# A change to a kernel

A Trainium2 kernel in raw Bass. Each change is traced through the code before it is run; then its result is given, and at the end why.

## The inputs

From the reference program:

~~~python
kernel_name = 'mk_vit_tower_cls_d1_tok_img768_r4_edfae6'
~~~

The reference program's inputs, by name, type and shape:

~~~text
x: float32 [16, 96, 96, 3]
cls_tok: float32 [1, 1, 192]
L0_tok_W: float32 [768, 192]
L0_tok_b: float32 [192]
L0_tok_pos_emb: float32 [36, 192]
L0_attn_w_attn: float32 [192, 576]
L0_attn_b_attn: float32 [576]
L0_attn_w_proj: float32 [192, 192]
L0_attn_b_proj: float32 [192]
L0_attn_w_mem: float32 [192, 384]
L0_attn_b_mem: float32 [384]
L0_attn_w_alpha: float32 [384, 192]
L0_attn_b_alpha: float32 [192]
L0_attn_memory_features: float32 [1, 100, 192]
L0_ffn_v_w: float32 [192]
L0_ffn_v_b: float32 []
L0_ffn_gate_w: float32 [192, 8]
L0_ffn_gate_b: float32 [8]
L0_ffn_w1: float32 [8, 192, 768]
L0_ffn_b1: float32 [8, 768]
L0_ffn_w2: float32 [8, 768, 192]
L0_ffn_b2: float32 [8, 192]
L0_ffn_out_w: float32 [2, 192]
L0_ffn_out_b: float32 [192]
L0_ffn_bk_scale: float32 [192]
~~~

## The kernel

This version passes the check below. Parts that the changes do not touch are left out, as marked.

~~~python
from contextlib import ExitStack
import concourse.bass as bass
from concourse import mybir
ALU = mybir.AluOpType
ACT = mybir.ActivationFunctionType
F32 = mybir.dt.float32
U32 = mybir.dt.uint32
I32 = mybir.dt.int32
BF16 = mybir.dt.bfloat16
AX_X = mybir.AxisListType.X
P = 128
# ... lines 12 to 38 stand in the diff
    FM = F // P
    U = B // 2
    with ExitStack() as ctx:
        def sb(name, shape, dt=F32):
            return ctx.enter_context(nc.sbuf_tensor(name, shape, dt))
        def sem(name):
            return ctx.enter_context(nc.semaphore(name))
        ps = ctx.enter_context(nc.psum_tensor("ps", [P, 8, 512], F32))
# ... lines 47 to 49 left out
        for name, width in CONSTS:
            named[name] = (at, at + width)
            at += width
        cst = sb("cst", [P, at])
        def const(name, rows=P):
            return cst[0:rows, named[name][0]:named[name][1]]
# ... lines 56 to 69 stand in the diff
        mv = sb("mv", [P, T, 2])
        eps = sb("eps", [P, T])
        half = sb("half", [P, T])
        rstd = sb("rstd", [P, T])
        xT = sb("xT", [P, 2, N])
        XR = B * 2 * S
        xrf = sb("xr", [P, 2 * XR + P])
        xr = xrf[:, 0:2 * XR].rearrange("p (m b r s) -> p m b r s", m=2, b=B, r=2)
        wsb = sb("wsb", [P, 16 * D + 2 * E + 2])
        wcol = [0]
        def weights(halves, n):
            c = wcol[0]
            wcol[0] += halves * n
            return wsb[:, c:c + halves * n].rearrange("p (a n) -> p a n", a=halves)
        wm = weights(2, 2 * D)
        wa = weights(2, 3 * D)
        wal = weights(4, D)
        wp = weights(2, D)
        gv = weights(2, E)
        vw = weights(2, 1)
        q = sb("q", [P, 2, N + 64])
        mid = sb("mid", [P, 2 * HH * N])
        kd = mid[:, :].rearrange("p (m j n) -> p m j n", m=2, j=HH)
        xg = mid[:, 0:NB * DS].rearrange("p (b n) -> p b n", b=NB)
        mf = sb("mf", [M, D])
        mT = sb("mT", [P, 2, M])
        mkd = sb("mkd", [P, 2, HH, M])
        mvz = sb("mvz", [P, NH, 32])
        NE_ = 4
        Eb = sb("Eb", [P, NE_, 512])
# ... lines 100 to 105 left out
        aT = sb("aT", [P, 2, N])
        a1T = sb("a1T", [P, 2, N])
        th = sb("th", [H, 2, 2, P])
        df = sb("df", [H, 2, 2, P])
        fT = sb("fT", [P, 2, N])
        lg = sb("lg", [P, T, E])
        m8 = sb("m8", [P, T, 8])
        i8 = sb("i8", [P, T, 8], U32)
# ... lines 114 to 118 left out
        ohs = sb("ohs", [P, T, E], BF16)
        trib = sb("trib", [P, P], BF16)
        oneb = sb("oneb", [P, P], BF16)
# ... lines 122 to 137 left out
        zero = sb("zero", [P, DS])
        comb = sb("comb", [P, 2, T, E])
        vrow = sb("vrow", [1, N])
        vrev = sb("vrev", [1, N])
        ar = sb("ar", [2 * B, S])
        asg = sb("asg", [2 * B, S])
        dre = sb("dre", [2 * B, S, 2])
        dsq = sb("dsq", [2 * B, 2])
        dn = sb("dn", [2 * B, 1])
        dri = sb("dri", [2 * B, 1])
        one32 = sb("one32", [2 * B, 1])
        bw = sb("bw", [B, S, 2])
        z = sb("z", [B, S, 2])
        zz = sb("zz", [B, S, 2])
        zn = sb("zn", [B, S])
        zr = sb("zr", [B, S])
        ft = sb("ft", [B, 2, S])
        R = E + 3
        feats = sb("feats", [R, N])
        ow = sb("ow", [R, D])
        bk = sb("bk", [R, D])
        W1 = early[:, 0:NW * 2 * F].rearrange("p (w a f) -> p w a f", w=NW, a=2)
        W2 = early[:, NW * 2 * F:NW * 2 * F + NW * FM * D].rearrange("p (w m n) -> p w m n", w=NW, m=FM)
        XT = sb("XT", [P, 2, 2, P])
# ... lines 162 to 168 stand in the diff
        xs_rows = xs_dram.rearrange("b p n -> (b p) n")
        sums = nc.dram_tensor("sums", [1 + N + P, D], F32).ap()
# ... lines 171 to 200 stand in the diff
        s_ag = sem("mean_and_variance")
        s_ve = sem("variance_plus_eps")
        s_rstd = sem("rstd_ready")
        s_xn = sem("tokens_normalised")
        s_xt = sem("tokens_transposed")
        s_xtc_a = sem("tokens_copied_by_act")
# ... lines 207 to 224 left out
        s_oc = {kind: sem(f"heads_copied_{kind}") for kind in ("self", "mem")}
# ... lines 226 to 248 left out
        s_w1 = [sem(f"hidden_weights_landed{i}") for i in range(NW)]
        s_w2 = [sem(f"output_weights_landed{i}") for i in range(NW)]
# ... lines 251 to 272 left out
        UNITS = []
# ... lines 274 to 279 left out
        for kind, _, _ in UNITS:
# ... lines 281 to 283 left out
        assert sum(1 for kind, _, _ in UNITS if kind == "mem") == 3 * T
# ... lines 285 to 289 left out
        LAST_UNIT = [max(i for i in range(NU) if UNITS[i][:1] + UNITS[i][1:2] == ("mem", t)
                         or i in SELF and 2 * S * UNITS[i][1] < P * t + ROWS[t]) for t in range(T)]
# ... lines 292 to 313 left out
        PAIRS = [-(-(P * t + ROWS[t]) // (2 * S)) for t in range(T)]
        def last_probs(i):
            return act_use["probs", i, 1 if UNITS[i][0] == "self" else 0]
        GROUPS = ((range(0, 3), slice(0, 3 * P)), (range(3, T), slice(3 * P, N)))
# ... lines 318 to 323 left out
        def repeated(m, a):
            b = slice(a * B // 2, (a + 1) * B // 2)
            return xr[:, m, b, :, :], xT[:, m, :].rearrange("p (b s) -> p b s", b=B)[:, b, None, :].broadcast_to([P, B // 2, 2, S])
        def unit_shape(i):
            kind, a, _ = UNITS[i]
            return (P, NH, S) if kind == "self" else (ROWS[a], 4, M)
# ... lines 330 to 336 stand in the diff
            m = ROWS[t]
            n = slice(P * t, P * t + m)
            eng.wait_ge(s_oc["self"], PAIRS[t])
            eng.wait_ge(s_oc["mem"], t + 1)
            eng.tensor_tensor(df[:, t % 2, :, 0:m], aT[0:H, :, n], a1T[0:H, :, n], ALU.subtract).then_inc(s_df, 1)
            eng.tensor_tensor(fT[0:H, :, n], aT[0:H, :, n], a1T[0:H, :, n], ALU.add).then_inc(s_df, 1)
        def blend(eng, t):
            m = ROWS[t]
            n = slice(P * t, P * t + m)
            eng.wait_ge(s_abr, act_use["blend", t] + 1)
            eng.wait_ge(s_df, 2 * t + 2)
            eng.tensor_tensor(df[:, t % 2, :, 0:m], th[:, t % 2, :, 0:m], df[:, t % 2, :, 0:m], ALU.mult).then_inc(s_fu, 1)
            eng.wait_ge(s_fu, t + 1)
# ... lines 350 to 379 stand in the diff
            sp.wait_ge(s_set, filled("bk"))
            sp.dma_start(bk[E:R, :], bk_scale.rearrange("(a n) -> a n", a=1).broadcast_to([3, D])).then_inc(s_ow, 16)
            def load_w1(b):
                w = b % NW
                e = nc.sync.value_load(ebi[0:1, b:b + 1], min_val=0, max_val=E - 1)
                if b >= NW:
                    sp.wait_ge(s_h1, 2 * (b - NW + 1))
                sp.dma_start(W1[0:H, w, :, :], w1[bass.DynSlice(e, 1)].rearrange("e (a p) f -> p (e a) f", p=H)).then_inc(s_w1[w], 16)
                sp.dma_start(W1[H:H + 1, w, 1, :], b1[bass.DynSlice(e, 1)]).then_inc(s_w1[w], 16)
            def load_w2(b):
                w = b % NW
                e = nc.sync.value_load(ebi[0:1, b:b + 1], min_val=0, max_val=E - 1)
                if b >= NW:
                    sp.wait_ge(s_y, b - NW + 1)
                sp.dma_start(W2[:, w, :, :], w2[bass.DynSlice(e, 1)].rearrange("e (m p) n -> p (e m) n", p=P)).then_inc(s_w2[w], 16)
            def load_tokens(b):
                r = nc.sync.value_load(row_i[0:1, b:b + 1], min_val=0, max_val=T * E)
                if b >= 4:
                    sp.wait_ge(s_xg[b % 4], 16 * (b // 4))
                sp.dma_start(xg[:, b, :], xs_dram[bass.DynSlice(r, 1)].rearrange("b p n -> p (b n)")).then_inc(s_xg[b % 4], 16)
            for t in range(T):
                sp.wait_ge(s_dbr, dve_use["proj", t] + 1)
                sp.dma_start(sums[1 + P * t:1 + P * t + ROWS[t], :], h[0:ROWS[t], t, :]).then_inc(s_res, 16)
            sp.wait_ge(s_eb, 1)
            sp.wait_ge(s_w1z, 1)
            load_w1(0)
            sp.wait_ge(s_brow, 1)
            sp.wait_ge(s_sct, 16 * 2 * T)
# ... lines 408 to 414 left out
            for b in range(3, NB):
# ... lines 416 to 418 left out
                if b == 12:
                    sp.wait_ge(s_side, 16 * len(SIDE))
                    sp.dma_start(acc[:, 0:T - 1, :], side[1:1 + P * (T - 1), :].rearrange("(t p) n -> p t n", p=P)).then_inc(s_sld, 16)
                    sp.dma_start(acc[0:ROWS[T - 1], T - 1, :], side[1 + P * (T - 1):1 + N, :]).then_inc(s_sld, 16)
            load_w2(NB - 1)
            sp.wait_ge(s_add, 16 * (NB - len(SIDE)))
            sp.wait_ge(s_acc, 32)
            sp.dma_start(out.rearrange("b s d -> (b s) d"), sums[1:1 + N, :]).then_inc(s_out, 16)
            sp.wait_ge(s_out, 16)
        @block.gpsimd
# ... lines 429 to 447 stand in the diff
            fill(q[:, :, N:N + 64], 0.0)
            fill(xrf[:, 2 * XR:2 * XR + P], 0.0)
            fill(Eb[:, :, 4 * M:], 0.0)
            fill(bk[:, :], 1.0)
            fill(one32[:, :], 1.0)
            fill(lg[:, :, :], 0.0)
            fill(m8[:, :, :], 0.0)
            fill(i8[:, :, :], 0)
            fill(ohs[:, :, :], 0.0)
            fill(oneb[:, :], 1.0)
            def rstd_of(t0, t1, n):
                pool.wait_ge(s_ag, t1 if n < len(GROUPS) else T + t1)
                pool.tensor_tensor(rstd[:, t0:t1], mv[:, t0:t1, 1], eps[:, t0:t1], ALU.add).then_inc(s_ve, 1)
                pool.wait_ge(s_ve, n + 1)
                pool.tensor_tensor(rstd[:, t0:t1], rstd[:, t0:t1], half[:, t0:t1], ALU.pow).then_inc(s_rstd, 1)
            for g, (tiles, _) in enumerate(GROUPS):
                rstd_of(tiles[0], tiles[-1] + 1, g)
            pool.wait_ge(s_rstd, len(GROUPS))
            for rows in (aT, a1T, fT, XT):
                fill(rows[H:P], 2.0 if rows is fT else 1.0)
            pool.wait_ge(s_set, filled("XT"))
            fill(feats[:, :], 1.0)
            fill(zero[:, :], 0.0)
            pool.wait_ge(s_set, filled("zero"))
            pool.dma_start(xs_rows.rearrange("(p b) n -> p b n", p=P), zero[:, None, :].broadcast_to([P, T * E + 1, DS])).then_inc(s_zs, 16)
            pool.dma_start(sums[1 + N:, :], zero[:, 0:D]).then_inc(s_dr, 16)
            pool.dma_start(side[1:1 + P * T, :].rearrange("(p t) n -> p t n", t=T), zero[:, None, 0:D].broadcast_to([P, T, D])).then_inc(s_dr, 16)
            pool.dma_start(side[1 + P * T:, :], zero[0:N + P - P * T, 0:D]).then_inc(s_dr, 16)
            pool.tensor_copy(xk[:, :, :, D], const("token")[:, None, :].broadcast_to([P, 2, T])).then_inc(s_id, 1)
# ... lines 477 to 479 left out
            def divide(i):
                m, nh, w = unit_shape(i)
                pool.wait_ge(s_ri, i + 1)
                e = unit_tile(Eb[:, i % NE_, :], i)
                pool.tensor_tensor(e, e, rs[0:m, i % NE_, 0:nh, None].broadcast_to([m, nh, w]), ALU.mult).then_inc(s_pr, 1)
            def scatter(t, k):
# ... lines 486 to 490 left out
                pool.indirect_dma_start(out=xs_rows, out_offset=bass.IndirectOffsetOnAxis(ap=sli[0:ROWS[t], t, k:k + 1], axis=0),
                                        in_=xk[0:ROWS[t], k, t, :], in_offset=None).then_inc(s_sct, 16)
# ... lines 493 to 508 left out
            for r, v in enumerate((vrow, vrev)):
                pool.dma_start(ar[B * r:B * r + B, :], v[:, :].rearrange("p (b s) -> p b s", b=B)).then_inc(s_ar, 16)
            def added(b):
                return len([a for a in range(b) if (a in SIDE) == (b in SIDE)])
            def add_blocks(b0, b1_):
                for b in range(b0, b1_):
# ... lines 515 to 519 left out
                    pool.indirect_dma_start(out=to, out_offset=bass.IndirectOffsetOnAxis(ap=slot_row[:, b:b + 1], axis=0),
                                            in_=ysb[:, b % 3, :], in_offset=None, compute_op=ALU.add).then_inc(s_to, 16)
# ... lines 522 to 525 left out
            pool.dma_start(bw[:, :, :], dre[B:2 * B, :, :]).then_inc(s_bwd, 16)
            pool.wait_ge(s_z, 1)
            for r in range(2):
                pool.dma_start(feats[E + r:E + r + 1, :].rearrange("p (b s) -> p b s", b=B), ft[:, r, :]).then_inc(s_fe, 16)
            add_blocks(9, 12)
            pool.wait_ge(s_ba, T)
            pool.wait_ge(s_add, 16 * added(12))
            pool.dma_start(sums[1:1 + P * (T - 1), :].rearrange("(t p) n -> p t n", p=P), acc[:, 0:T - 1, :], accum_op=ALU.add).then_inc(s_acc, 16)
            pool.dma_start(sums[1 + P * (T - 1):1 + N, :], acc[0:ROWS[T - 1], T - 1, :], accum_op=ALU.add).then_inc(s_acc, 16)
            pool.wait_ge(s_acc, 32)
# ... lines 536 to 547 stand in the diff
                act.activation(xT[0:H, 1, n], group_bank(g, 1), ACT.Copy).then_inc(s_xtc_a, 1)
            act.wait_ge(s_mt, 1)
            act.wait_ge(s_set, filled("mT"))
            act.activation(mT[0:H, :, :], ps[0:H, 0, 0:256].rearrange("p (a m) -> p a m", a=2)[:, :, 0:M], ACT.Copy).then_inc(s_mtc, 1)
            for a in range(2):
                n = token_half(a)
                act.wait_ge(s_k, 2 * a + 1)
                for j in range(HH):
                    act.activation(kd[:, 0, j, n], ps[:, QK_BANK[a][0], 0:N2], ACT.Copy, scale=headmask[:, j:j + 1]).then_inc(s_kc_a, 1)
                for m in range(2):
                    act.wait_ge(s_q, 2 * a + m + 1)
                    act.activation(q[:, m, n], ps[:, QK_BANK[a][2 + m], 0:N2], ACT.Copy).then_inc(s_qc, 1)
                act.wait_ge(s_xtc_v, a + 1)
                act.activation(*repeated(0, a), ACT.Copy).then_inc(s_xr_a, 1)
                if a == 0:
                    act.wait_ge(s_mkv, 1)
                    for j in range(HH):
                        act.activation(mkd[:, :, j, :], ps[:, 2, 0:256].rearrange("p (a m) -> p a m", a=2)[:, :, 0:M], ACT.Copy,
                                       scale=headmask[:, j:j + 1]).then_inc(s_mkc, 1)
            def exps(i):
                act.wait_ge(s_dbr, dve_use["scores", i] + 1)
                e = unit_tile(Eb[:, i % NE_, :], i)
                act.activation(e, e, ACT.Exp).then_inc(s_exp, 1)
            def copy_probs(i):
                kind, a, g = UNITS[i]
                for r in range(2 if kind == "self" else 1):
# ... lines 574 to 579 left out
                    if kind == "self":
                        act.activation(PTs[:, k % NPT, 0:3 * P], bank[:, 0:3 * P], ACT.Copy).then_inc(s_abr, 1)
                    else:
                        m = ROWS[a]
                        act.activation(PTs[:, k % NPT, :].rearrange("p (c m) -> p c m", c=4)[:, :, 0:m],
                                       bank.rearrange("p (c m) -> p c m", c=4)[:, :, 0:m], ACT.Copy).then_inc(s_abr, 1)
            def halves_bank(u, m):
                return ps[0:H, ACT_BANK[u % 3], 0:2 * P].rearrange("p (a m) -> p a m", a=2)[:, :, 0:m]
            def copy_heads(i):
                kind, a, g = UNITS[i]
                o = ps[0:H, O_BANK, O_COL[kind]:O_COL[kind] + 256].rearrange("p (a m) -> p a m", a=2)
                if kind == "self":
                    w = 2 * S
                    act.wait_ge(s_o, i + 1)
                    act.activation(aT[0:H, :, w * a:w * a + w], o[:, :, 0:w], ACT.Copy).then_inc(s_oc[kind], 1)
                elif g == 2:
                    m = ROWS[a]
                    act.wait_ge(s_o, i + 1)
                    act.activation(a1T[0:H, :, P * a:P * a + m], o[:, :, 0:m], ACT.Copy).then_inc(s_oc[kind], 1)
            def tanh(t):
# ... lines 600 to 603 left out
                act.activation(th[:, t % 2, :, 0:ROWS[t]], halves_bank(u, ROWS[t]), ACT.Tanh, scale=0.5).then_inc(s_abr, 1)
            def copy_tokens(t):
                m = ROWS[t]
                u = act_use["turn", t]
                act.wait_ge(s_abf, u + 1)
                act.activation(xT[0:H, :, P * t:P * t + m], halves_bank(u, m), ACT.Copy).then_inc(s_abr, 1)
                act.activation(xk[0:m, 1, t, 0:D], xk[0:m, 0, t, 0:D], ACT.Copy)
# ... lines 611 to 629 left out
            for b in range(NB):
                act.wait_ge(s_bt, b + 1)
                act.wait_ge(s_set, filled("XT"))
                act.activation(XT[0:H, b % 2, :, :], ps[0:H, 6 + b % 2, 0:256].rearrange("p (a m) -> p a m", a=2), ACT.Copy).then_inc(s_btc, 1)
# ... lines 634 to 638 left out
                                   ACT.Gelu_apprx_tanh).then_inc(s_ge, 1)
        @block.vector
        def _(dve):
            dve.memset(wsb[H:P, :], 0.0).then_inc(s_wz, 1)
            step = {s_sv: 0, s_lgz: 0, s_tk: 0}
            def link(ins, s=s_sv):
# ... lines 645 to 659 stand in the diff
                dve.wait_ge(s_st, T * n + t + 1)
                dve.bn_aggr(mv[0:m, t, :], st6[0:m, t, :]).then_inc(s_ag, 1)
            def normalise_group(g):
                dve.wait_ge(s_rstd, g + 1)
                for t in GROUPS[g][0]:
                    m = ROWS[t]
# ... lines 666 to 674 stand in the diff
                    normalise_group(0)
            def copy_group(g):
                tiles, n = GROUPS[g]
                dve.wait_ge(s_xt, tiles[-1] + 1)
                dve.tensor_copy(xT[0:H, 0, n], group_bank(g, 0)).then_inc(s_xtc_v, 1)
            dve.wait_ge(s_set, filled("xT"))
# ... lines 681 to 683 left out
            for a in range(2):
# ... lines 685 to 690 left out
                if a == 0:
                    dve.wait_ge(s_mkv, 2)
                    dve.wait_ge(s_set, filled("mvz"))
                    mvv = ps[0:M, 0, 0:D].rearrange("p (j a d) -> p j a d", a=2, d=DH)
                    for a in range(2):
                        dve.tensor_copy(mvz[0:M, a::2, DH * a:DH * a + DH], mvv[:, :, a, :]).then_inc(s_mvc, 1)
# ... lines 697 to 701 left out
            def shift(i):
# ... lines 703 to 707 left out
                dve.tensor_tensor(unit_tile(Eb[:, i % NE_, :], i), unit_tile(ps[:, DVE_BANK[u % 3], :], i),
                                  mx[0:m, i % NE_, 0:nh, None].broadcast_to([m, nh, w]), ALU.subtract).then_inc(s_dbr, 1)
            def sums(i):
                m, nh, w = unit_shape(i)
                dve.wait_ge(s_exp, i + 1)
                dve.tensor_reduce(sm[0:m, i % NE_, 0:nh], unit_tile(Eb[:, i % NE_, :], i), AX_X, ALU.add).then_inc(s_sum, 1)
# ... lines 714 to 717 left out
            def mask_values(i):
# ... lines 719 to 722 left out
                dve.tensor_tensor(vbd[:, u % 2, :, :], ps[:, V_BANK, 0:2 * D].rearrange("p (a n) -> p a n", a=2),
                                  vmask[:, None, :].broadcast_to([P, 2, D]), ALU.mult).then_inc(s_vc, 1)
            def project(t):
# ... lines 726 to 728 left out
                dve.scalar_tensor_tensor(out=h[0:m, t, :], in0=ps[0:m, DVE_BANK[u % 3], 0:D], scalar=0.5, in1=h[0:m, t, :],
                                         op0=ALU.mult, op1=ALU.add).then_inc(s_dbr, 1)
                dve.wait_ge(s_dbr, u + 1)
                moments(1, t)
            def normalise(t):
                m = ROWS[t]
                dve.wait_ge(s_rstd, len(GROUPS) + t + 1)
                dve.tensor_scalar(xk[0:m, 0, t, 0:D], h[0:m, t, :], mv[0:m, t, 0:1], rstd[0:m, t:t + 1], ALU.subtract, ALU.mult).then_inc(s_xn, 1)
            def choose(t):
# ... lines 738 to 740 left out
                dve.tensor_copy(lg[0:m, t, :], ps[0:m, DVE_BANK[u % 3], 0:E]).then_inc(s_dbr, 1)
# ... lines 742 to 744 left out
                dve.tensor_tensor(g1[:, t:t + 1], m8[:, t, 1:2], m8[:, t, 0:1], ALU.subtract).then_inc(s_g1, 1)
# ... lines 746 to 748 left out
                dve.tensor_tensor(ohs[:, t, :], oh[:, 0, t, :], oh[:, 1, t, :], ALU.add).then_inc(s_oh, 1)
            def place(t):
# ... lines 751 to 765 left out
                dve.tensor_tensor(xk[:, 1, t, D + 1:D + 2], g2[:, t:t + 1], xk[:, 0, t, D + 1:D + 2], ALU.mult).then_inc(s_xk, 1)
            dve.tensor_copy(trib[:, :], const("before"))
            dve.wait_ge(s_set, len(FILLS))
# ... lines 769 to 797 left out
            route(dve.tensor_tensor(cmp8[:, :, :], nblk[:, None, :].broadcast_to([P, E, E]), const("through").rearrange("p (a e) -> p a e", a=E), ALU.mult))
# ... lines 799 to 809 left out
            dve.tensor_copy(vrev[:, :].rearrange("p (b s) -> p b s", b=B), vrow[:, :].rearrange("p (b s) -> p b s", b=B)[:, :, ::-1]).then_inc(s_vrc, 1)
            for k in range(2):
                route(dve.tensor_tensor(comb[:, k, :, :], oh[:, k, :, :], xk[:, k, :, D + 1:D + 2].broadcast_to([P, T, E]), ALU.mult))
            dve.tensor_tensor(comb[:, 0, :, :], comb[:, 0, :, :], comb[:, 1, :, :], ALU.add).then_inc(s_cb, 1)
            def copy_block(b):
                if b % 4 == 0:
# ... lines 816 to 820 left out
                    dve.tensor_tensor(slot_row[:, n], xg[:, n, D], slot_dummy[:, n], ALU.add).then_inc(s_row, 1)
# ... lines 822 to 827 left out
            dve.wait_ge(s_set, filled("feats"))
            dve.tensor_copy(feats[0:E, :], psf[0:E, 4 * 512:4 * 512 + N]).then_inc(s_ctc, 1)
            dve.wait_ge(s_ar, 32)
            link(dve.tensor_scalar(ar[:, :], ar[:, :], -2.0, None, ALU.add))
            link(dve.tensor_tensor(asg[:, :], ar[:, :], const("alternate", 2 * B), ALU.mult))
            dve.tensor_copy(dre[:, 0, 1:2], one32[:, :])
            link(dve.tensor_copy(dre[:, 0, 0:1], asg[:, 0:1]))
            for n in range(1, S):
# ... lines 836 to 838 left out
                link(dve.tensor_reduce(dn[:, :], dsq[:, :], AX_X, ALU.add))
                link(dve.reciprocal(dri[:, :], dn[:, :]))
                dve.tensor_scalar(dre[:, n, 0:1], dre[:, n - 1, 0:1], dri[:, 0:1], asg[:, n:n + 1], ALU.mult, ALU.add)
                link(dve.tensor_scalar(dre[:, n, 1:2], dre[:, n - 1, 1:2], dri[:, 0:1], 1.0, ALU.mult, ALU.add))
            dve.tensor_tensor(dre[:, :, 0], dre[:, :, 0], const("alternate", 2 * B), ALU.mult).then_inc(s_sn, 1)
            dve.wait_ge(s_bwd, 16)
            rev = bw[:, ::-1, :]
            link(dve.tensor_tensor(z[:, :, :], dre[0:B, :, :], rev, ALU.add))
            link(dve.tensor_tensor(z[:, :, 0], z[:, :, 0], ar[0:B, :], ALU.subtract))
            link(dve.tensor_scalar(z[:, :, 1], z[:, :, 1], -1.0, None, ALU.add))
            link(dve.tensor_tensor(zz[:, :, :], z[:, :, :], z[:, :, :], ALU.mult))
            link(dve.tensor_reduce(zn[:, :], zz[:, :, :], AX_X, ALU.add))
            link(dve.reciprocal(zr[:, :], zn[:, :]))
            link(dve.tensor_tensor(ft[:, :, :], z[:, :, :].rearrange("p s c -> p c s"), zr[:, None, :].broadcast_to([B, 2, S]), ALU.mult))
            dve.tensor_scalar(ft[:, :, :], ft[:, :, :], -10.0, 10.0, ALU.max, ALU.min).then_inc(s_z, 1)
            dve.wait_ge(s_ow, 64)
            dve.tensor_tensor(ow[:, :], ow[:, :], bk[:, :], ALU.mult).then_inc(s_owb, 1)
            for b in range(9, NB):
                if b == 12:
                    for t in range(T):
                        m = ROWS[t]
                        dve.wait_ge(s_sp, t + 1)
                        dve.wait_ge(s_sld, 32)
                        dve.tensor_tensor(acc[0:m, t, :], ps[0:m, 6 + t % 2, 256:256 + D], acc[0:m, t, :], ALU.add).then_inc(s_ba, 1)
                copy_block(b)
        @block.tensor
        def _(pe):
# ... lines 866 to 899 stand in the diff
                for m in range(2):
                    o = ps[:, 2, 128 * m:128 * m + M]
                    pe.matmul(o, wm[:, 0, H * m:H * m + P], mT[:, 0, :], start=True, stop=False)
                    ins = pe.matmul(o, wm[:, 1, H * m:H * m + P], mT[:, 1, :], start=False, stop=True)
                ins.then_inc(s_mkv, 1)
                pe.matmul(ps[0:M, 0, 0:D], mT[:, 0, :], wm[:, 0, D:2 * D], start=True, stop=False)
                pe.matmul(ps[0:M, 0, 0:D], mT[:, 1, :], wm[:, 1, D:2 * D], start=False, stop=True).then_inc(s_mkv, 1)
            for g, (tiles, _) in enumerate(GROUPS):
                for t in tiles:
                    m = ROWS[t]
                    c = P * (t - tiles[0])
                    pe.wait_ge(s_xn, t + 1)
# ... lines 912 to 918 stand in the diff
            ins.then_inc(s_mt, 1)
            pe.wait_ge(s_wat, 32)
            pe.wait_ge(s_h, T)
            for a in range(2):
                if a == 1:
                    memory_products()
                pe.wait_ge(s_xtc_a, a + 1)
                pe.wait_ge(s_xtc_v, a + 1)
                for b, col in enumerate((D, D + H, 0, H)):
# ... lines 928 to 931 left out
                    pe.matmul(o, wa[:, 0, col:col + P], xT[:, 0, token_half(a)], start=True, stop=False)
                    pe.matmul(o, wa[:, 1, col:col + P], xT[:, 1, token_half(a)], start=False, stop=True).then_inc(s_k if b < 2 else s_q, 1)
# ... lines 934 to 946 left out
            def scores(i):
                kind, a, g = UNITS[i]
                s = dve_bank(dve_use["scores", i])
                if kind == "self":
                    for r in range(2):
                        n0 = (2 * a + r) * S
                        for m in range(2):
                            ins = pe.matmul(s[64 * r:64 * r + 64, HH * S * m:HH * S * (m + 1)], q[:, m, n0:n0 + 64],
                                            kd[:, m, :, n0:n0 + S], start=True, stop=True)
                else:
                    rows = ROWS[a]
                    for m, h0, h1, c0_ in (((0, 0, 4, 0),), ((0, 4, 6, 0), (1, 0, 2, 2 * M)), ((1, 2, 6, 0),))[g]:
                        ins = pe.matmul(s[0:rows, c0_:c0_ + (h1 - h0) * M], q[:, m, P * a:P * a + rows], mkd[:, m, h0:h1, :],
                                        start=True, stop=True)
                ins.then_inc(s_dbf, 1)
            def values(i):
# ... lines 963 to 965 left out
                for r in range(2):
                    o = ps[:, V_BANK, D * r:D * (r + 1)]
                    c = (2 * u + r) * 2 * S
                    pe.matmul(o, xrf[:, c:c + P], wa[:, 0, 2 * D:3 * D], start=True, stop=False)
                    ins = pe.matmul(o, xrf[:, XR + c:XR + c + P], wa[:, 1, 2 * D:3 * D], start=False, stop=True)
                ins.then_inc(s_v, 1)
            def transposes(i):
                kind, a, g = UNITS[i]
                e = Eb[:, i % NE_, :]
                pe.wait_ge(s_pr, i + 1)
                for r in range(2 if kind == "self" else 1):
                    o = act_bank(act_use["probs", i, r])
                    if kind == "self":
                        for c in range(3):
                            h0 = 2 * (3 * r + c) * S
                            ins = pe.transpose(o[:, P * c:P * c + P], e[:, h0:h0 + P], ident)
                    else:
                        m = ROWS[a]
                        for c in range(4):
                            ins = pe.transpose(o[:, P * c:P * c + m], e[0:m, c * M:c * M + P], ident[0:m, 0:m])
                    ins.then_inc(s_abf, 1)
            def heads(i):
                kind, a, g = UNITS[i]
                o = ps[:, O_BANK, O_COL[kind]:O_COL[kind] + 256]
# ... lines 990 to 993 left out
                if kind == "self":
                    pe.wait_ge(s_abr, last_probs(i) + 1)
                    pe.wait_ge(s_vc, a + 1)
                    for c in range(6):
                        pt = PTs[:, (PT0[i] + c // 3) % NPT, P * (c % 3):P * (c % 3) + P]
                        for r in range(2):
                            c0_ = (c // 3) * P + r * S
                            ins = pe.matmul(o[32 * (c % 3):32 * (c % 3) + 32, c0_:c0_ + S], vbd[:, a % 2, r, 32 * c:32 * c + 32],
                                            pt[:, 64 * r:64 * r + S], start=True, stop=True)
                else:
                    pe.wait_ge(s_abr, last_probs(i) + 1)
                    m = ROWS[a]
                    pt = PTs[:, PT0[i] % NPT, :]
                    for c in range(4):
                        j = 2 * g + c // 2
                        ins = pe.matmul(o[32 * (j % 3):32 * (j % 3) + 32, (j // 3) * P:(j // 3) * P + m], mvz[:, 4 * g + c, :],
                                        pt[:, P * c:P * c + m], start=(c % 2 == 0), stop=(c % 2 == 1))
                ins.then_inc(s_o, 1)
            def blend(t):
# ... lines 1013 to 1019 stand in the diff
                    c = slice(H * a, H * a + H)
                    z = o[0:H, P * a:P * a + m]
                    for k, (w, x_) in enumerate(((0, aT[:, 0, n]), (1, aT[:, 1, n]), (2, a1T[:, 0, n]), (3, a1T[:, 1, n]))):
                        ins = pe.matmul(z, wal[:, w, c], x_, start=(k == 0), stop=(k == 3))
                ins.then_inc(s_abf, 1)
            def project_tile(t):
                m = ROWS[t]
# ... lines 1027 to 1029 left out
                pe.matmul(o, fT[:, 0, n], wp[:, 0, :], start=True, stop=False)
                pe.matmul(o, fT[:, 1, n], wp[:, 1, :], start=False, stop=True).then_inc(s_dbf, 1)
            def turn(t):
                m = ROWS[t]
                o = act_bank(act_use["turn", t])
                pe.wait_ge(s_xn, T + t + 1)
                pe.transpose(o[0:H, 0:m], xk[0:m, 0, t, 0:H], ident[0:m, 0:m])
                pe.transpose(o[0:H, P:P + m], xk[0:m, 0, t, H:D], ident[0:m, 0:m]).then_inc(s_abf, 1)
            def gate(t):
# ... lines 1039 to 1045 stand in the diff
            def rank(t):
                o = dve_bank(dve_use["rank", t])
                pe.wait_ge(s_oh, t + 1)
                ins = pe.matmul(o[:, 0:E], trib[:, :], ohs[:, t, :], start=True, stop=(t == 0))
                for r in range(t):
                    ins = pe.matmul(o[:, 0:E], oneb[:, :], ohs[:, r, :], start=False, stop=(r == t - 1))
                if t == T - 1:
                    for r in range(T):
                        ins = pe.matmul(o[:, E:2 * E], oneb[:, :], ohs[:, r, :], start=(r == 0), stop=(r == T - 1))
# ... lines 1055 to 1077 left out
            for a in range(2):
                n = slice(a * N2, (a + 1) * N2)
                pe.matmul(ps[0:1, 4 + a, 0:N2], vw[:, 0, :], xT[:, 0, n], start=True, stop=False)
                ins = pe.matmul(ps[0:1, 4 + a, 0:N2], vw[:, 1, :], xT[:, 1, n], start=False, stop=True)
            ins.then_inc(s_vr, 1)
            pe.wait_ge(s_abr, len(act_use))
            for _ in range(4):
                pe.matmul(ps[:, 2, 0:3 * P], ident, cst[:, 0:3 * P], start=True, stop=True)
# ... lines 1086 to 1092 left out
            def spread(b):
# ... lines 1094 to 1096 left out
                for m in range(2):
                    ins = pe.transpose(ps[0:H, 6 + b % 2, P * m:P * m + P], xg[:, b, H * m:H * m + H], ident)
                ins.then_inc(s_bt, 1)
            def hidden(b):
                w = b % NW
                pe.wait_ge(s_w1[w], 32 * (b // NW + 1))
# ... lines 1103 to 1105 left out
                for f in range(FM):
                    o = ps[:, 2 * (b % 2) + f // 3, P * (f % 3):P * (f % 3) + P]
                    pe.matmul(o, W1[:, w, 0, P * f:P * f + P], XT[:, b % 2, 0, :], start=True, stop=False)
                    ins = pe.matmul(o, W1[:, w, 1, P * f:P * f + P], XT[:, b % 2, 1, :], start=False, stop=True)
                    if f % 3 == 2:
                        ins.then_inc(s_h1, 1)
            def outputs(b):
                w = b % NW
                if b >= 2:
                    pe.wait_ge(s_yc, b - 1)
                pe.wait_ge(s_w2[w], 16 * (b // NW + 1))
                o = ps[:, 4 + b % 2, 0:D]
                for f in range(FM):
                    if f % 3 == 0:
                        pe.wait_ge(s_ge, 2 * b + f // 3 + 1)
                    ins = pe.matmul(o, hT[:, b % 2, f, :], W2[:, w, f, :], start=(f == 0), stop=(f == FM - 1))
                ins.then_inc(s_y, 1)
            spread(0)
            for b in range(NB):
# ... lines 1125 to 1133 left out
                if b == 12:
                    pe.wait_ge(s_owb, 1)
                    pe.wait_ge(s_fe, 32)
                    for t in range(T):
                        m = ROWS[t]
                        if t >= 2:
                            pe.wait_ge(s_ba, t - 1)
                        pe.wait_ge(s_btc, 14)
# ... lines 1142 to 1151 stand in the diff
    from concourse import mybir as _mybir
# ... lines 1153 to 1164 stand in the diff
        "ident": p == _np.arange(128),
        "headmask": p // 16 == _np.arange(6),
        "vmask": p // 37 == (_np.arange(192) // 16) % 2,
        "iota": e + 0 * p,
        "blocks_from": 128 * _np.arange(5) + 0 * p,
        "through": (e[None, :] <= e[:, None]).reshape(1, 64) + 0 * p,
        "block": _np.arange(17) + 0 * p,
        "no_token": 100 * (128 * _np.arange(5) + p >= 592),
        "before": p < _np.arange(128),
        "region": 640 * e + 0 * p,
        "token": 128 * _np.arange(5) + p + 1,
        "dummy": 593 + p,
# ... lines 1177 to 1184 stand in the diff
    return r.results[0]["out_0"]
~~~

## The check

Each version is built for the chip and then run in the instruction-level simulator with its race detector on. The run must end, and the outputs must be finite and agree with the reference within bounds. A version can fail by a data race, a semaphore race, a deadlock, NaN or inf, wrong values, a read of memory that it has not written, or a refusal by the build. The simulator fills memory that was never written with NaN and refuses most reads of bytes that still belong to an earlier tile.

## Change 1, to the kernel above

~~~diff
--- before.py
+++ after.py
@@ -12,27 +12,18 @@
 CONSTS = (("ident", 128), ("headmask", 6), ("vmask", 192), ("iota", 8), ("blocks_from", 5), ("through", 64),
           ("block", 17), ("no_token", 5), ("before", 128), ("alternate", 37),
           ("region", 8), ("token", 5), ("dummy", 1))
-def vit_block(nc, x, cls_tok, tok_w, tok_b, pos_emb, w_attn, b_attn, w_proj, b_proj, w_mem, b_mem, w_alpha, b_alpha,
-              memory, v_w, v_b, gate_w, gate_b, w1, b1, w2, b2, out_w, out_b, bk_scale, consts, out):
-    B, IMG, _, CH = x.shape
-    PDIM, D = tok_w.shape
-    GRID = 6
-    PATCH = IMG // GRID
-    NP_ = GRID * GRID
-    S = NP_ + 1
+def vit_block(nc, patches, places, weights_in, biases_in, memory, w1, b1, w2, b2, out_w, out_b, bk_scale, consts, out):
+    B, S, D = out.shape
     N = B * S
+    CK = patches.shape[0]
     N2 = N // 2
     NH, DH = 12, 16
-    M = memory.shape[1]
+    M = memory.shape[0]
     E, _, F = w1.shape
     H = D // 2
     HH = NH // 2
     T = -(-N // P)
     ROWS = [min(P, N - P * t) for t in range(T)]
-    ROW = CH * PATCH
-    IH = 2
-    CK = PDIM // P
-    GW = GRID
     NB = (2 * N - E) // P + E
     DS = D + 2
     NW = 3
@@ -56,14 +47,9 @@
         ident = const("ident")
         headmask = const("headmask")
         vmask = const("vmask")
-        early = sb("early", [P, 2 * PATCH * IMG * CH])
-        xs = early[0:B * GRID, 0:PATCH * IMG * CH].rearrange("p (i j) -> p i j", i=PATCH)
-        xp = early[0:B * GRID, PATCH * IMG * CH:].rearrange("p (g i j) -> p g i j", g=GW, i=PATCH)
-        wt = sb("wt", [P, CK, D])
-        pT = sb("pT", [P, CK, B, S])
-        sel = sb("sel", [S, B, S])
-        pc = sb("pc", [S, D])
-        bb = sb("bb", [S, D])
+        early = sb("early", [P, NW * 2 * F + NW * FM * D])
+        pT = sb("pT", [P, CK, N + D])
+        sel = sb("sel", [S + 1, N + D])
         h = sb("h", [P, T, D])
         xn = sb("xn", [P, T, D])
         st6 = sb("st6", [P, T, 6])
@@ -162,7 +148,7 @@
         hT = sb("hT", [P, 2, FM, P])
         ysb = sb("ysb", [P, 3, D])
         acc = sb("acc", [P, T, D])
-        xk = pT[:, :, :, :].rearrange("p c b s -> p (c b s)")[:, 0:2 * T * DS].rearrange("p (k t n) -> p k t n", k=2, t=T)
+        xk = pT[:, :, :].rearrange("p c n -> p (c n)")[:, 0:2 * T * DS].rearrange("p (k t n) -> p k t n", k=2, t=T)
         slot_dummy = sb("slot_dummy", [P, NB])
         slot_row = sb("slot_row", [P, NB], U32)
         xs_dram = nc.dram_tensor("slots_in", [T * E + 1, P, DS], F32).ap()
@@ -171,30 +157,22 @@
         side = nc.dram_tensor("side", [1 + N + P, D], F32).ap()
         SIDE = range(1, 9, 2)
         s_cst = sem("consts_landed")
-        s_x = [sem(f"image_rows_landed{i}") for i in range(IH)]
-        s_wt = sem("patch_weights_landed")
+        s_x = [sem(f"patches_landed{i}") for i in range(CK)]
         s_pos = sem("positions_landed")
         s_mem = sem("memory_landed")
         s_wat = sem("attn_weights_landed")
         s_wal = sem("alpha_weights_landed")
-        s_gw = sem("gate_weights_landed")
         s_ow = sem("spec_weights_landed")
         s_set = sem("pool_setup")
         s_wz = sem("weight_rows_cleared")
         s_w1z = sem("expert_weight_rows_cleared")
-        s_sel = sem("selector_ready")
-        s_pc = sem("positions_ready")
         s_mt = sem("memory_transposed")
         s_mtc = sem("memory_transposed_copied")
         s_mkv = sem("memory_kv_ready")
         s_mkc = sem("memory_keys_spread")
         s_mvc = sem("memory_values_spread")
-        s_xp = sem("patch_rows_gathered")
         s_xr_a = sem("tokens_repeated_by_act")
         s_xr_v = sem("tokens_repeated_by_dve")
-        s_pt = sem("patches_transposed")
-        s_ptc_a = sem("patches_copied_by_act")
-        s_ptc_v = sem("patches_copied_by_dve")
         s_tok = sem("tokens_summed")
         s_h = sem("tokens_copied")
         s_st = sem("moments_taken")
@@ -330,7 +308,7 @@
         def unit_tile(buf, i):
             m, nh, w = unit_shape(i)
             return buf[0:m, 0:nh * w].rearrange("p (h w) -> p h w", h=nh)
-        FILLS = "bb pT mv eps half mT xT mvz q xrf Eb bk one32 lg m8 i8 ohs oneb aT a1T fT XT feats zero".split()
+        FILLS = "mv eps half mT xT mvz q xrf Eb bk one32 lg m8 i8 ohs oneb aT a1T fT XT feats zero".split()
         def filled(name):
             return FILLS.index(name) + 1
         def half_blend(eng, t):
@@ -350,30 +328,19 @@
             eng.tensor_tensor(fT[0:H, :, n], fT[0:H, :, n], df[:, t % 2, :, 0:m], ALU.add).then_inc(s_ft, 1)
         @block.sync
         def _(sp):
-            xv = x.rearrange("b (g i) j c -> (b g) i (j c)", i=PATCH)
             sp.dma_start(cst[:, :], consts).then_inc(s_cst, 16)
-            for ih in range(IH):
-                sp.dma_start(xs[:, 8 * ih:8 * ih + 8, :], xv[:, 8 * ih:8 * ih + 8, :]).then_inc(s_x[ih], 16)
-            sp.dma_start(wt[:, :, :], tok_w.rearrange("(c p) n -> p c n", p=P)).then_inc(s_wt, 16)
-            def halves(dst, src, s):
-                sp.dma_start(dst, src.rearrange("(a p) n -> p a n", p=H)).then_inc(s, 16)
+            sp.dma_start(sel[:, :], places).then_inc(s_pos, 16)
+            for c in range(CK):
+                sp.dma_start(pT[:, c, :], patches[c]).then_inc(s_x[c], 16)
             def row(dst, src, s):
                 sp.dma_start(dst, src.rearrange("(a n) -> a n", a=1)).then_inc(s, 16)
-            halves(wa[0:H, :, :], w_attn, s_wat)
-            sp.dma_start(mf[:, :], memory[0]).then_inc(s_mem, 16)
-            halves(wm[0:H, :, :], w_mem, s_mem)
+            first = 10 * D
+            sp.dma_start(mf[:, :], memory).then_inc(s_mem, 16)
+            sp.dma_start(wsb[0:H, 0:first], weights_in[:, 0:first]).then_inc(s_wat, 16)
             sp.wait_ge(s_wz, 1)
-            row(wa[H:H + 1, 1, :], b_attn, s_wat)
-            row(wm[H:H + 1, 1, :], b_mem, s_mem)
-            halves(wal[0:H, :, :], w_alpha, s_wal)
-            row(wal[H:H + 1, 3, :], b_alpha, s_wal)
-            halves(wp[0:H, :, :], w_proj, s_wal)
-            row(wp[H:H + 1, 1, :], b_proj, s_wal)
-            halves(gv[0:H, :, :], gate_w, s_gw)
-            row(gv[H:H + 1, 1, :], gate_b, s_gw)
-            for m in range(2):
-                sp.dma_start(vw[0:H, m, :], v_w.rearrange("(p a) -> p a", a=1)[H * m:H * m + H]).then_inc(s_gw, 16)
-            sp.dma_start(vw[H:H + 1, 1, :], v_b).then_inc(s_gw, 16)
+            sp.dma_start(wsb[H:H + 1, 0:first], biases_in[:, 0:first]).then_inc(s_wat, 16)
+            sp.dma_start(wsb[0:H, first:], weights_in[:, first:]).then_inc(s_wal, 16)
+            sp.dma_start(wsb[H:H + 1, first:], biases_in[:, first:]).then_inc(s_wal, 16)
             sp.dma_start(ow[0:E, :], b2).then_inc(s_ow, 16)
             sp.dma_start(ow[E:E + 2, :], out_w).then_inc(s_ow, 16)
             row(ow[E + 2:E + 3, :], out_b, s_ow)
@@ -429,19 +396,9 @@
         def _(pool):
             def fill(dst, value):
                 pool.memset(dst, value).then_inc(s_set, 1)
-            pool.dma_start(pc[0:1, :], cls_tok[0]).then_inc(s_pos, 16)
-            pool.dma_start(pc[1:S, :], pos_emb).then_inc(s_pos, 16)
-            pool.dma_start(bb[1:S, :], tok_b.rearrange("(a n) -> a n", a=1).broadcast_to([NP_, D])).then_inc(s_pos, 16)
-            fill(bb[0:1, :], 0.0)
-            fill(pT[:, :, :, 0:1], 0.0)
-            pool.wait_ge(s_cst, 16)
-            pool.tensor_copy(sel[:, :, :], ident[0:S, None, 0:S].broadcast_to([S, B, S])).then_inc(s_sel, 1)
             fill(mv[:, :, :], 1.0)
             fill(eps[:, :], 1e-5)
             fill(half[:, :], -0.5)
-            pool.wait_ge(s_pos, 48)
-            pool.wait_ge(s_set, filled("bb"))
-            pool.tensor_tensor(pc[:, :], pc[:, :], bb[:, :], ALU.add).then_inc(s_pc, 1)
             fill(mT[:, :, :], 1.0)
             fill(xT[:, :, :], 1.0)
             fill(mvz[:, :, :], 0.0)
@@ -536,12 +493,9 @@
             add_blocks(12, NB)
         @block.scalar
         def _(act):
-            for n in range(1, 2 * CK, 2):
-                act.wait_ge(s_pt, n + 1)
-                c, g = n // 2, n % 2
-                act.activation(pT[:, c, :, 1:S].rearrange("p b (gh gw) -> p gw b gh", gw=GRID)[:, 3 * g:3 * g + 3],
-                               ps[:, n % 4, 0:3 * B * GRID].rearrange("p (gw b gh) -> p gw b gh", gw=3, b=B),
-                               ACT.Copy).then_inc(s_ptc_a, 1)
+            for t in range(T):
+                act.wait_ge(s_tok, t + 1)
+                act.activation(h[0:ROWS[t], t, :], ps[0:ROWS[t], 3 + t, 0:D], ACT.Copy).then_inc(s_h, 1)
             act.wait_ge(s_set, filled("xT"))
             for g, (tiles, n) in enumerate(GROUPS):
                 act.wait_ge(s_xt, tiles[-1] + 1)
@@ -645,15 +599,6 @@
                 step[s] += 1
                 ins.then_inc(s, 1)
                 dve.wait_ge(s, step[s])
-            for ih in range(IH):
-                dve.wait_ge(s_x[ih], 16)
-                dve.tensor_copy(xp[:, :, 8 * ih:8 * ih + 8, :], xs[:, 8 * ih:8 * ih + 8, :].rearrange("p i (g j) -> p g i j", g=GW)).then_inc(s_xp, 1)
-            dve.wait_ge(s_set, filled("pT"))
-            for n in range(0, 2 * CK, 2):
-                dve.wait_ge(s_pt, n + 1)
-                c, g = n // 2, n % 2
-                dve.tensor_copy(pT[:, c, :, 1:S].rearrange("p b (gh gw) -> p gw b gh", gw=GRID)[:, 3 * g:3 * g + 3],
-                                ps[:, n % 4, 0:3 * B * GRID].rearrange("p (gw b gh) -> p gw b gh", gw=3, b=B)).then_inc(s_ptc_v, 1)
             def moments(n, t):
                 m = ROWS[t]
                 dve.bn_stats(st6[0:m, t, :], h[0:m, t, :]).then_inc(s_st, 1)
@@ -666,9 +611,6 @@
                     dve.tensor_scalar(xn[0:m, t, :], h[0:m, t, :], mv[0:m, t, 0:1], rstd[0:m, t:t + 1], ALU.subtract, ALU.mult).then_inc(s_xn, 1)
             dve.wait_ge(s_set, filled("mv"))
             for t in range(T):
-                m = ROWS[t]
-                dve.wait_ge(s_tok, t + 1)
-                dve.tensor_copy(h[0:m, t, :], ps[0:m, 4 + t % 4, 0:D]).then_inc(s_h, 1)
                 dve.wait_ge(s_h, t + 1)
                 moments(0, t)
                 if t == 3:
@@ -866,34 +808,17 @@
             pe.wait_ge(s_cst, 16)
             for _ in range(4):
                 pe.matmul(ps[:, 7, 0:3 * P], ident, cst[:, 0:3 * P], start=True, stop=True)
-            for n in range(2 * CK):
-                c, g = n // 2, n % 2
-                if n >= 4:
-                    if n % 2:
-                        pe.wait_ge(s_ptc_a, (n - 4) // 2 + 1)
-                    else:
-                        pe.wait_ge(s_ptc_v, (n - 4) // 2 + 1)
-                pe.wait_ge(s_xp, c // (CK // IH) + 1)
-                for a in range(3):
-                    patch = xp[:, 3 * g + a, :, :].rearrange("p i j -> p (i j)")
-                    ins = pe.transpose(ps[:, n % 4, a * 96:a * 96 + 96], patch[:, P * c:P * c + P], ident[0:96, 0:96])
-                ins.then_inc(s_pt, 1)
-            pe.wait_ge(s_sel, 1)
-            pe.wait_ge(s_pc, 1)
-            pe.wait_ge(s_wt, 16)
-            pe.wait_ge(s_ptc_a, CK)
-            pe.wait_ge(s_ptc_v, CK)
-            self_ = sel[:, :, :].rearrange("p b s -> p (b s)")
+            pe.wait_ge(s_pos, 16)
             for t in range(T):
                 m = ROWS[t]
-                if t >= 4:
-                    pe.wait_ge(s_h, t - 3)
-                o = ps[0:m, 4 + t % 4, 0:D]
-                pe.matmul(o, self_[:, P * t:P * t + m], pc[:, :], start=True, stop=False)
-                for c in range(CK):
-                    ins = pe.matmul(o, pT[:, c, :, :].rearrange("p b s -> p (b s)")[:, P * t:P * t + m], wt[:, c, :],
-                                    start=False, stop=(c == CK - 1))
-                ins.then_inc(s_tok, 1)
+                pe.matmul(ps[0:m, 3 + t, 0:D], sel[:, P * t:P * t + m], sel[:, N:N + D], start=True, stop=False)
+            for c in range(CK):
+                pe.wait_ge(s_x[c], 16)
+                for t in range(T):
+                    m = ROWS[t]
+                    ins = pe.matmul(ps[0:m, 3 + t, 0:D], pT[:, c, P * t:P * t + m], pT[:, c, N:N + D], start=False, stop=(c == CK - 1))
+                    if c == CK - 1:
+                        ins.then_inc(s_tok, 1)
             def memory_products():
                 pe.wait_ge(s_mtc, 1)
                 pe.wait_ge(s_xtc_a, 1)
@@ -912,7 +837,7 @@
                     for a in range(2):
                         ins = pe.transpose(group_bank(g, a)[:, c:c + m], xn[0:m, t, H * a:H * a + H], ident[0:m, 0:m])
                     ins.then_inc(s_xt, 1)
-            pe.wait_ge(s_mem, 48)
+            pe.wait_ge(s_mem, 16)
             pe.wait_ge(s_xtc_v, 1)
             for m in range(2):
                 ins = pe.transpose(ps[0:H, 0, 128 * m:128 * m + M], mf[:, H * m:H * m + H], ident[0:M, 0:M])
@@ -1013,7 +938,7 @@
                 m = ROWS[t]
                 n = slice(P * t, P * t + m)
                 o = act_bank(act_use["blend", t])
-                pe.wait_ge(s_wal, 64)
+                pe.wait_ge(s_wal, 32)
                 pe.wait_ge(s_oc["self"], PAIRS[t])
                 pe.wait_ge(s_oc["mem"], t + 1)
                 for a in range(2):
@@ -1039,7 +964,6 @@
                 m = ROWS[t]
                 n = slice(P * t, P * t + m)
                 o = dve_bank(dve_use["gate", t])[0:m, 0:E]
-                pe.wait_ge(s_gw, 80)
                 pe.wait_ge(s_abr, act_use["turn", t] + 1)
                 pe.matmul(o, xT[:, 0, n], gv[:, 0, :], start=True, stop=False)
                 pe.matmul(o, xT[:, 1, n], gv[:, 1, :], start=False, stop=True).then_inc(s_dbf, 1)
@@ -1142,10 +1066,6 @@
                         pe.matmul(ps[0:m, 6 + t % 2, 256:256 + D], feats[:, P * t:P * t + m], ow[:, :], start=True, stop=True).then_inc(s_sp, 1)
                     pe.wait_ge(s_ba, T)
             outputs(NB - 1)
-_INS = ["x", "cls_tok", "L0_tok_W", "L0_tok_b", "L0_tok_pos_emb", "L0_attn_w_attn", "L0_attn_b_attn", "L0_attn_w_proj",
-        "L0_attn_b_proj", "L0_attn_w_mem", "L0_attn_b_mem", "L0_attn_w_alpha", "L0_attn_b_alpha", "L0_attn_memory_features",
-        "L0_ffn_v_w", "L0_ffn_v_b", "L0_ffn_gate_w", "L0_ffn_gate_b", "L0_ffn_w1", "L0_ffn_b1", "L0_ffn_w2", "L0_ffn_b2",
-        "L0_ffn_out_w", "L0_ffn_out_b", "L0_ffn_bk_scale"]
 def kernel(**inputs):
     import numpy as _np
     import concourse.bacc as _bacc
@@ -1153,12 +1073,33 @@
     from concourse.bass_utils import run_bass_kernel_spmd as _run
     nc = _bacc.Bacc("TRN2", target_bir_lowering=False, num_devices=1)
     arrays, args = {}, []
-    for name in _INS:
-        a = _np.ascontiguousarray(inputs[name])
-        if a.ndim == 0:
-            a = a.reshape(1, 1)
+    given = {name: _np.asarray(a, dtype=_np.float32) for name, a in inputs.items()}
+    def give(name, a):
+        a = _np.ascontiguousarray(a)
         arrays[f"in_{name}"] = a
         args.append(nc.dram_tensor(f"in_{name}", a.shape, _mybir.dt.from_np(a.dtype), kind="ExternalInput").ap())
+    tokens, width = 16 * 37, 192
+    x = given["x"].reshape(16, 6, 16, 6, 16, 3).transpose(2, 4, 5, 0, 1, 3).reshape(768, 16, 36)
+    x = _np.concatenate([_np.zeros((768, 16, 1), _np.float32), x], axis=2).reshape(6, 128, tokens)
+    give("patches", _np.concatenate([x, given["L0_tok_W"].reshape(6, 128, width)], axis=2))
+    s = _np.arange(tokens)[None, :] % 37
+    row = _np.arange(38)[:, None]
+    where = _np.where(row < 36, s == row + 1, _np.where(row == 36, s == 0, s > 0)).astype(_np.float32)
+    rows = _np.concatenate([given["L0_tok_pos_emb"], given["cls_tok"][0], given["L0_tok_b"][None, :]], axis=0)
+    give("places", _np.concatenate([where, rows], axis=1))
+    def halves(name, n):
+        w = given[name].reshape(-1, 96, n)
+        return w.transpose(1, 0, 2).reshape(96, -1)
+    def last_half(name, halves_, n):
+        return _np.concatenate([_np.zeros((1, (halves_ - 1) * n), _np.float32), given[name].reshape(1, n)], axis=1)
+    give("weights", _np.concatenate([halves("L0_attn_w_mem", 384), halves("L0_attn_w_attn", 576), halves("L0_attn_w_alpha", 192),
+                                     halves("L0_attn_w_proj", 192), halves("L0_ffn_gate_w", 8), halves("L0_ffn_v_w", 1)], axis=1))
+    give("biases", _np.concatenate([last_half("L0_attn_b_mem", 2, 384), last_half("L0_attn_b_attn", 2, 576),
+                                    last_half("L0_attn_b_alpha", 4, 192), last_half("L0_attn_b_proj", 2, 192),
+                                    last_half("L0_ffn_gate_b", 2, 8), last_half("L0_ffn_v_b", 2, 1)], axis=1))
+    give("memory", given["L0_attn_memory_features"][0])
+    for name in ("w1", "b1", "w2", "b2", "out_w", "out_b", "bk_scale"):
+        give(name, given[f"L0_ffn_{name}"])
     p = _np.arange(128)[:, None]
     e = _np.arange(8)
     tables = {
@@ -1177,8 +1118,7 @@
         "alternate": 1 - 2 * (_np.arange(37) % 2) + 0 * p,
     }
     consts = _np.concatenate([tables[name] for name, _ in CONSTS], axis=1).astype(_np.float32)
-    arrays["in_consts"] = consts
-    args.append(nc.dram_tensor("in_consts", consts.shape, _mybir.dt.float32, kind="ExternalInput").ap())
+    give("consts", consts)
     args.append(nc.dram_tensor("out_0", (16, 37, 192), _mybir.dt.float32, kind="ExternalOutput").ap())
     vit_block(nc, *args)
     r = _run(nc, [arrays], core_ids=[0])
~~~

### Trace

1. The hunks in order.
   - Signature and sizes: B, S, D come from `out.shape`; CK = patches.shape[0]; M = memory.shape[0]; GRID, IH, GW and others go.
   - Buffers: `early` becomes NW*2*F + NW*FM*D; `wt`, `pc`, `bb` go; `pT` is [P, CK, N+D]; `sel` is [S+1, N+D]; `xk` is re-viewed on the new `pT`.
   - Semaphores: `s_x` has CK entries; `s_wt, s_gw, s_sel, s_pc, s_xp, s_pt, s_ptc_a, s_ptc_v` go.
   - `FILLS` loses `bb pT`.
   - Sync queue: packed loads of places, patches, memory, weights and biases.
   - Pool: position loads, `sel` copy, `pc` add and the `s_cst`/`s_pos` waits go.
   - Scalar: patch copies become copies of PSUM banks 3..7 into `h`.
   - Vector: image gather, patch copies and the `h` copy go.
   - Tensor: patch transposes go; token sums run over c, then t, into banks 3+t; waits on `s_mem`, `s_wal`, `s_gw` change.
   - Host: packing of inputs.

2. Sizes. N = 16*37 = 592, T = 5, ROWS = 128, 128, 128, 128, 80, CK = 6, D = 192, H = 96, E = 8. `patches` is (6,128,784) and `pT[:, c, :]` is [128, 784], which match. `places` has 36+1+1 = 38 rows and 592+192 = 784 columns; `sel` is [38, 784]. `early` must hold the slices of W1 and W2, which end at exactly NW*2*F + NW*FM*D. SBUF: `pT` grows by 1152 floats per partition and `sel` by 192, but `wt` gives back 1152 and `pc` and `bb` give back 384, so space is not in question.

3. Is the patch order the old one? Old feature order was i, then (j c), from `"p i j -> p (i j)"` with rows `(j c)`; tokens ran `(gh gw)` after column 0. The host reshapes to (b, gh, i, gw, j, c) and transposes (2,4,5,0,1,3) to i, j, c, b, gh, gw, then (768,16,36), with a zero column in front. Chunk c holds features 128c..128c+127, and `L0_tok_W.reshape(6, 128, width)` splits the same way. The order matches.

4. Position rows. For row < 36, `s == row + 1` selects pos_emb[row]; row 36 selects cls_tok at s = 0; row 37 adds tok_b for s > 0. Old: `pc[0]` was cls with `bb[0]` = 0, and `pc[1:S]` was pos_emb + tok_b. Equal up to rounding.

5. Packed weights. Columns are allotted as wm 2*384 = 768, wa 2*576 = 1152, wal 4*192 = 768, wp 384, gv 16, vw 2. The split `first = 10 * D` = 1920 = 768+1152, on the wa/wal border. The host concatenates mem, attn, alpha, proj, gate, v in that order; `halves` gives p, then (a n), the same as `"(a p) n -> p a n"`. `last_half` puts zeros in all halves but the last, and lengths are 768, 1152, 768, 384, 16, 2. The bias row overwrites the memset's zeros with zeros where there was no bias. Argument order of `give` is patches, places, weights, biases, memory, w1, b1, w2, b2, out_w, out_b, bk_scale, consts, out, the same as the signature.

6. Weight waits. `s_wat` receives two DMAs, 32, and `pe.wait_ge(s_wat, 32)` is the full count. wm also rides on it: is `memory_products` after that wait? It is called inside the `for a` loop at a == 1, after the wait. `pe.wait_ge(s_mem, 16)` covers `mf` alone, which is the only thing the next transposes read besides `ident`. `s_wal` has two DMAs, 32, awaited in full in `blend`. gv now rides on it: `gate(t)` waits `s_abr` for `turn`, which needs `s_xn` from `normalise`, which needs the projected `h`, whose projection reads the `fT` that the blend made; PE itself passed the `s_wal` wait in blend. vw is read later in PE order. The bias DMAs touch row 96, memset by Vector over 96..127, and wait `s_wz`; weight DMAs touch rows 0..95 only. No overlap.

7. Token sums. PE waits `s_cst`, runs four warm-up matmuls into bank 7, then waits `s_pos` 16 and issues for t = 0..4 a start=True matmul into banks 3..7 with K = 38. For c = 0 it waits `s_x[0]` 16 and adds to all five banks; the middle c = 3 waits `s_x[3]`; c = 5 closes each and raises `s_tok` to 1..5. Could open groups clear one another? The Trainium skill's PSUM page says a first matmul clears bits over its own 2 KiB bank only; the five groups are in five banks. Bank 7's warm-up precedes in TensorE order and matmuls complete in program order. Each later matmul has the same m as its opener, so no stale row is added in the part read.

8. Scalar reads bank 3+t after `s_tok` t+1, over 0:ROWS[t] and 0:192, all written. While it reads bank 3, PE writes bank 4 or above. Scalar may read PSUM and write fp32 SBUF. `s_h` rises 1..5; Vector waits t+1 before `moments(0, t)`, so `h` is ordered before bn_stats and `normalise_group`.

9. Does PE reuse a bank before Scalar leaves it? Group 0 transposes wait `s_xn`, which Vector raises only at t == 3, hence `s_h` >= 4; only bank 7 (tile 4) may still be pending. `group_bank` is left out. The lines printed hint at its place: memory is transposed into bank 0 behind `s_xtc_v` 1, and `memory_products` writes bank 2 behind `s_xtc_a` 1 without waiting for group 1. This suggests banks 0..3 for the groups. Bank 3 holds tile 0, long read by then. Nothing printed puts group 0 in bank 7. QK products follow `pe.wait_ge(s_h, T)`, so all five banks are free.

10. `xk` lies on the first 1940 floats of 4704 in `pT`. First writer: Pool's `xk[:, :, :, D]` copy. Pool has passed `s_rstd` 2, from `s_ag` 5, from `s_h` 5, from `s_tok` 5, on the last matmul that reads `pT`. The same chain runs back to PE's `s_cst`, so Pool's lost `s_cst` wait does not leave `const("token")` unordered.

11. Scalar's and Vector's lost waits: Vector's first printed const reads (vmask, before) lie after many PE signals; Scalar's headmask follows `s_k` from PE. Both are ordered behind `s_cst`.

12. `FILLS` against calls: mv, eps, half, mT, xT, mvz, then q through oneb (ten), then aT, a1T, fT, XT, then feats, zero: 22 names, 22 fills, same order. `filled("mv")` = 1 is the first memset. Eps and half are read by Pool at their own partitions, each core writing and reading its own 16, after many other fills.

13. Deadlock: Scalar waits PE; PE waits DMAs only until `s_xn`; Sync's early wait is `s_wz`, Vector's first instruction. Vector at t == 3 waits Pool's `s_rstd` 1, which needs `s_ag` 3, already raised. No cycle. Hidden uses of a removed name cannot be seen; `s_gw`'s old five increments (80) had their wait in `gate`, now removed.

14. Forecast: no fault found. The riskiest access is Scalar's read of bank 7 beside group 0 transposes, resting on the unprinted `group_bank`; for later PE work it is closed by `pe.wait_ge(s_h, T)`. The `xk` overlay is closed by `pool.wait_ge(s_rstd, len(GROUPS))`. A pass is expected.

Verdict before the run: it passes the check (chance of passing: 88 in 100).

### Result

The version failed with a data race.

~~~text
RaceCondition: Single-core race (core 0)
READ(eps) without proper synchronization with prior op WRITE(eps) which is Pool instruction #6, but this READ is only synchronized with Pool instructions through #5.
Prior Instruction I-935 :  PL Memset out=[dt.float32@eps_set:[[5, 128], [1, 5]]] mode=Const constant=925353388  update:S[pool_setup]++1
Current Instruction I-951 :  PL TensorTensor wait:S[mean_and_variance]>=3 out=[dt.float32@rstd_set:[[5, 128], [1, 3]]] in=[dt.float32@mv_set+1:[[10, 128], [2, 3]], dt.float32@eps_set:[[5, 128], [1, 3]]] op=AluOpType.add  update:S[variance_plus_eps]++1
~~~

## Trying a fix

The message names the first `rstd_of` add on Pool (`s_ag` >= 3, output `rstd`, 3 columns). It reads `eps`, whose memset is Pool instruction #6, while the read is ordered only behind Pool instructions through #5. `fill(mv[:, :, :], 1.0)` stands just before that memset, and Vector waits only for `filled("mv")`, now 1, before the moments that raise `s_ag`. Before the change, Pool's `pc` add came after the fills of `eps` and `half`, and PE waited for its `s_pc` before the token sums; `s_ag` therefore carried both fills back to Pool. Removing that add and wait set the race off. Step 12 relied on program order and core ownership instead of a wait. A repair must order Pool behind both constants' fills. Waiting for `filled("half")`, which is 3, before the `rstd_of` loop does so for every later call as well, and needs no longer wait in Vector.

~~~diff
--- before.py
+++ after.py
@@ -418,4 +418,5 @@
                 pool.wait_ge(s_ve, n + 1)
                 pool.tensor_tensor(rstd[:, t0:t1], rstd[:, t0:t1], half[:, t0:t1], ALU.pow).then_inc(s_rstd, 1)
+            pool.wait_ge(s_set, filled("half"))
             for g, (tiles, _) in enumerate(GROUPS):
                 rstd_of(tiles[0], tiles[-1] + 1, g)
~~~

The three counted `s_set` increments belong to `mv`, `eps` and `half`, so both constants are written before any `rstd_of` read. The later increments come from the same Pool queue, after the counted ones, so they should not race with the wait. All three fills stand ahead of it, so it cannot deadlock. The remaining risk is another ordering that the removed `s_pc`, `s_sel` or patch waits supplied to a left-out line, or an unexpected bank in `group_bank`. Chance of passing: 85 in 100.

The patched version passed the check.

The pass confirms that one wait for three fills orders the constants; it does not show what a chip does, where the patched version was not run. It cures the fault and gives up no part of the change. Vector's `filled("mv")` wait raised to `filled("half")` should serve too, untested. "Vector waits only for `filled("mv")`" holds for `s_set` alone: `dve.wait_ge(s_h, t + 1)` also precedes the moments.

## Why change 1 failed

The deciding rule comes from the message: Pool's program order alone does not order a read after an earlier Pool write. The read must be ordered by a wait or an explicit drain, and a wait that leads back to a signal from a Pool compute instruction issued after the write is enough. Before the change `filled("mv")`, then 3, did not reach `eps`, fill 4, either; the `pc` add, issued after both fills, gave the protection.

On a chip harm is not expected (not run). Both instructions start at partition 0 over 128 partitions, so each Q7 core reads what it wrote itself, with 14 fills between; the Trainium skill's GPSIMD hazard concerns partitions a different core wrote.

The trace in hindsight. Step 12 went wrong: "Eps and half are read by Pool at their own partitions, each core writing and reading its own 16, after many other fills." It argued from the cores and from issue order, without asking which semaphore ordered the read for the race detector. The "no fault found" of step 14 rests on it. The explicit `pool.wait_ge(s_ve, n + 1)` between two Pool instructions, and the deleted `pool.wait_ge(s_set, filled("bb"))` before the `pc` add that read `bb`, showed that this kernel does not lean on Pool's program order.

Steps 11 and 13 looked at removed waits but never at what the removed `s_pc` increment had ordered besides `pc`. `half` was not a second fault by the same reckoning: the `s_ve` wait covers a Pool instruction issued after its fill. A new wait for `filled("eps")` alone should therefore serve too, untested; the try's "A repair must order Pool behind both constants' fills" asked the new wait for more than it had to give. The counts of 22 fills, 1940 and 4704 floats hold.

To carry over. When a change deletes an instruction that raised a semaphore, follow that signal through the other engines and list every earlier write of the same engine it vouched for; then check that each later read of those writes, on the same engine too, is still ordered behind them by the waits that remain.
